# A change to a kernel

A Trainium2 kernel in raw Bass. Each change is traced through the code before it is run; then its result is given, and at the end why.

## The inputs

From the reference program:

~~~python
kernel_name = 'mk_pixart_seq_d4_seqx_r4_d05e4d'
~~~

The reference program's inputs, by name, type and shape:

~~~text
x: float32 [2, 1024, 256]
ctx_1024: float32 [2, 64, 256]
cond_1024: float32 [2, 256]
L0_xcond_Wq: float32 [256, 256]
L0_xcond_bq: float32 [256]
L0_xcond_Wkv: float32 [256, 512]
L0_xcond_bkv: float32 [512]
L0_xcond_Wp: float32 [256, 256]
L0_xcond_bp: float32 [256]
L0_xcond_Wss_q: float32 [256, 512]
L0_xcond_bss_q: float32 [512]
L0_xcond_Wss_kv: float32 [256, 512]
L0_xcond_bss_kv: float32 [512]
L1_xcond_ln_gamma: float32 [256]
L1_xcond_ln_beta: float32 [256]
L1_xcond_Wq: float32 [256, 256]
L1_xcond_Wk: float32 [256, 256]
L1_xcond_Wv: float32 [256, 256]
L1_xcond_router_W: float32 [768, 3]
L1_xcond_router_b: float32 [3]
L1_xcond_e_w1: float32 [3, 768, 512]
L1_xcond_e_b1: float32 [3, 512]
L1_xcond_e_w2: float32 [3, 512, 256]
L1_xcond_e_b2: float32 [3, 256]
L1_xcond_gate_w1: float32 [768, 256]
L1_xcond_gate_b1: float32 [256]
L1_xcond_gate_w2: float32 [256, 256]
L1_xcond_gate_b2: float32 [256]
L1_xcond_out_w: float32 [256, 256]
L1_xcond_out_b: float32 [256]
L2_xcond_W_mod: float32 [256, 1536]
L2_xcond_b_mod: float32 [1536]
L2_xcond_W_qkv: float32 [256, 768]
L2_xcond_b_qkv: float32 [768]
L2_xcond_W_proj: float32 [256, 256]
L2_xcond_b_proj: float32 [256]
L2_xcond_W_qc: float32 [256, 256]
L2_xcond_b_qc: float32 [256]
L2_xcond_W_kvc: float32 [256, 512]
L2_xcond_b_kvc: float32 [512]
L2_xcond_W_cproj: float32 [256, 256]
L2_xcond_b_cproj: float32 [256]
L2_xcond_W_mlp1: float32 [256, 1024]
L2_xcond_b_mlp1: float32 [1024]
L2_xcond_W_mlp2: float32 [1024, 256]
L2_xcond_b_mlp2: float32 [256]
L3_xcond_w_ada: float32 [256, 2304]
L3_xcond_b_ada: float32 [2304]
L3_xcond_w_qkv: float32 [256, 768]
L3_xcond_b_qkv: float32 [768]
L3_xcond_w_so: float32 [256, 256]
L3_xcond_b_so: float32 [256]
L3_xcond_w_q: float32 [256, 256]
L3_xcond_b_q: float32 [256]
L3_xcond_w_kv: float32 [256, 512]
L3_xcond_b_kv: float32 [512]
L3_xcond_w_co: float32 [256, 256]
L3_xcond_b_co: float32 [256]
L3_xcond_w_m1: float32 [256, 2048]
L3_xcond_b_m1: float32 [2048]
L3_xcond_w_m2: float32 [1024, 256]
L3_xcond_b_m2: float32 [256]
~~~

## The kernel

This version passes the check below. Parts that the changes do not touch are left out, as marked.

~~~python
from contextlib import ExitStack
import numpy as np
import concourse.bass as bass
import concourse.mybir as mybir
F32 = mybir.dt.float32
F32R = mybir.dt.float32r
ALU = mybir.AluOpType
ACT = mybir.ActivationFunctionType
X = mybir.AxisListType.X
P = 128
D = 256
KC = D // P
B = 2
L = 1024
T = L // P
NB = 2
TB = T // NB
BLK = TB * P
H = 16
HD = D // H
HC = P // HD
S = 64
SHIFT = 64
E = 3
RH = 512
MC = E * RH // P
HID = 1024
NC_HID = HID // P
TOPK = 16
VS = HD + 1
QK_SCALE = float(HD) ** -0.5
L1_SCALE = float(D) ** -0.5
EPS5, EPS6 = 1e-5, 1e-6
LOWEST = -3.4028234663852886e38
M_SC_Q, M_SH_Q, M_SC_KV, M_SH_KV = 0, 2, 4, 6
M_SH_A, M_SC_A, M_G_A, M_SH_M, M_SC_M, M_G_M = 8, 10, 12, 14, 16, 18
M3_SH_SA, M3_SC_SA, M3_G_SA, M3_SH_CA, M3_SC_CA, M3_G_CA, M3_SH_ML, M3_SC_ML, M3_G_ML = range(20, 38, 2)
N_MOD = 38
M_BG = 38
GATED = (M_G_A, M_G_M, M3_G_SA, M3_G_CA, M3_G_ML)
SCALES = (M_SC_Q, M_SC_KV, M_SC_A, M_SC_M, M3_SC_SA, M3_SC_CA, M3_SC_ML)
M_HB = 48
N_MC = 62
C_BQ0, C_BP0, C_BK0, C_GAMMA, C_BETA, C_GB2, C_OUTB = range(62, 76, 2)
C_BQ2, C_BK2, C_BQC, C_BKC, C_BCP, C_BM1 = 76, 78, 80, 82, 84, 86
C_BQ3, C_BK3, C_BQ3C, C_BK3C, C_BM13 = 94, 96, 98, 100, 102
C_COND = 118
N_COL = 122
N_LN, N_Q, N_RES, N_CA = 8, 3, 8, 3
# ... lines 50 to 56 stand in the diff
LEAD = 22
N_RA = 12 * 16
# ... lines 59 to 64 stand in the diff
        base = (nc.sbuf_base + 63) // 64 * 64
        top = [base]
        def at(name, shape, dt, offset):
            return nc.alloc_sbuf_tensor_at(name, shape, dt, offset=offset)
        def keep(name, shape, dt=F32):
            size = int(np.prod(shape[1:])) * 4
            o = top[0]
            top[0] = o + (size + 31) // 32 * 32
            return at(name, shape, dt, o)
        def region(size):
            o = top[0]
            top[0] += size
            return o
        def sem(name):
            return es.enter_context(nc.semaphore(name))
        ident = keep("ident", [P, P])
        head_mask = keep("head_mask", [P, HC])
        ones_ctx = keep("ones_ctx", [P, 32])
        ones_win = keep("ones_win", [P, 2, 32])
        minus_half = keep("minus_half", [P, TB])
        sel3 = keep("sel3", [E, E, P])
        b2 = keep("b2", [E, D])
        vb2 = keep("vb2", [P, D])
        vb3 = keep("vb3", [P, D])
        rb = keep("rb", [P, E])
        colT = keep("colT", [P, N_COL])
        mod2 = keep("mod2", [P, B, N_MC])
        kT2 = keep("kT2", [P, 3, KC, B, S])
        v_ctx2 = keep("v_ctx2", [P, B, 3, HC, 32])
        kw2 = keep("kw2", [P, KC, B, S])
        N_VW = E * RH + D + E
        vw2 = keep("vw2", [P, B, N_VW])
        rc2 = keep("rc2", [P, B, E])
        mod = keep("mod", [P, N_MC])
        v_ctx = keep("v_ctx", [P, 3, HC, 32])
        kw = keep("kw", [P, KC, S + E])
        kT = keep("kT", [P, 3, KC, S])
        rc = keep("rc", [P, E])
        x = keep("x", [P, T, D])
        hT = keep("hT", [P, NB, KC, BLK])
# ... lines 105 to 117 left out
        RA = region(40 * 1024 + 64)
# ... lines 119 to 123 left out
        def weights(start, items):
            made, o = [], start
            for name, shape in items:
                made.append(at(name, shape, F32, o))
                o += (int(np.prod(shape[1:])) * 4 + 31) // 32 * 32
            return made, o
        (wq0, wp0, w1, w2, wv2, wg1, wg2, wout, wqk2), e0 = weights(RA, [
            ("wq0", [P, KC, D]), ("wp0", [P, KC, D]), ("w1", [P, E, KC, RH]),
            ("w2", [P, MC, D]), ("wv2", [P, KC, D]), ("wg1", [P, KC, D]), ("wg2", [P, KC, D]), ("wout", [P, KC, D]),
            ("wqk2", [P, KC, 2 * D])])
# ... lines 134 to 156 left out
        yT = at("yT", [P, NB, KC, BLK], F32, RF)
        qT = at("qT", [P, NB, KC, BLK], F32, RF + 8 * K1)
        oT = at("oT", [P, NB, KC, BLK], F32, RF + 8 * K1)
        ring = at("ring", [P, 4, BLK], F32, RF + 16 * K1)
        kblk = at("kblk", [P, KC, HC, S], F32, RF + 16 * K1)
        rs = at("rs", [P, BLK], F32, RF + 20 * K1)
# ... lines 163 to 170 left out
        p1T = at("p1T", [P, NB, BLK], F32R, RC2 + 8 * K1)
        p1lo = at("p1lo", [S, NB, BLK], F32R, RF + 8 * K1)
        gT = at("gT", [P, NB, KC, BLK], F32, RC2 + 12 * K1)
        g1 = [at("g1_0", [P, KC, BLK], F32, RC2 + 20 * K1), at("g1_1", [P, KC, BLK], F32, RF + 44 * K1)]
        p1 = at("p1", [P, NB, TB, 2, S], F32, RF + 24 * K1)
        pT = at("pT", [E, NB, BLK], F32, RF + 28 * K1)
        p_bc = at("p_bc", [P, NB, E, BLK], F32, RF + 32 * K1)
        rT = [at("rT_0", [P, KC, BLK], F32, RF + 44 * K1), at("rT_1", [P, KC, BLK], F32, RC2 + 20 * K1)]
        qx = at("qx", [P, 4, L], F32R, RA)
        kx = at("kx", [P, 4, L], F32R, RA + 16 * K1)
        dense = [at(n, [P, L], F32R, o) for n, o in (("q_hi", RC2 + 8 * K1), ("q_lo", RA + 32 * K1),
                                                     ("k_hi", RC2), ("k_lo", RC2 + 4 * K1))]
        v2 = at("v2", [P, T, H * VS + HD], F32, RC2 + 12 * K1)
        pt = at("pt", [P, 8, L], F32, RF + 16 * K1)
        full = [hT[:, qk].rearrange("p c q -> p (c q)") for qk in range(2)]
        accS = at("accS", [P, 2, BLK], F32, RF + 8 * K1)
        w1s = at("w1s", [P, 2, KC, HID], F32R, RA)
        w2s = at("w2s", [P, 2, NC_HID, D], F32R, RA + 16 * K1)
        hs = at("hs", [P, NB, 2, KC, BLK], F32R, RF + 24 * K1)
        gelu = at("gelu", [P, 4, BLK], F32, RA + 32 * K1)
        gelus = [at("gelu_hi", [P, 4, BLK], F32R, RF + 16 * K1), at("gelu_lo", [P, 4, BLK], F32R, RF + 40 * K1)]
        gate3 = [at("gate3_0", [P, 4, BLK], F32, RA), at("gate3_1", [P, 4, BLK], F32, RF + 16 * K1)]
        up3 = [at("up3_0", [P, 4, BLK], F32, RA + 8 * K1), at("up3_1", [P, 4, BLK], F32, RF + 24 * K1)]
# ... lines 194 to 196 left out
        kT3 = at("kT3", [P, NB, KC, BLK], F32, RA + 16 * K1)
        ps = es.enter_context(nc.psum_tensor("ps", [P, 8, 512], F32))
# ... lines 199 to 222 left out
        fill_ld, spread_ld, mrow_ld = sem("fill_ld"), [sem(f"spread_ld{i}") for i in range(4)], [sem("mrow_ld0"), sem("mrow_ld1")]
# ... lines 224 to 227 left out
        v_done, v_ready, v2_clear = sem("v_done"), sem("v_ready"), sem("v2_clear")
        ring_ready, ring_read, hi_ready, lo_ready, full_done, full_ready = (sem(n) for n in (
            "ring_ready", "ring_read", "hi_ready", "lo_ready", "full_done", "full_ready"))
# ... lines 231 to 246 left out
        def load_rows(eng, first, last):
            r = 0
            for i, name in enumerate(vectors):
# ... lines 250 to 262 left out
        def _(sp):
            sp.dma_start(s_ctx[:, :], g["ctx_1024"].rearrange("b s d -> (b s) d")).then_inc(ctx_ld, 16)
            sp.dma_start(ident[:, :], g["c_ident"]).then_inc(ident_ld, 16)
# ... lines 266 to 271 left out
            for tile, name, part in ((s_gev, "L1_xcond_gate_w1", 1), (s_gan, "L1_xcond_gate_w1", 2),
                                     (s_rev, "L1_xcond_router_W", 1), (s_ran, "L1_xcond_router_W", 2)):
                sp.dma_start(tile[:, :, :], rows(g[name][part * D:(part + 1) * D, :])).then_inc(s_l1_ld, 16)
# ... lines 275 to 278 left out
            for tile, name, a, z in ((vb2, "L2_xcond_b_qkv", 2 * D, 3 * D), (vb3, "L3_xcond_b_qkv", 2 * D, 3 * D),
                                     (rb, "L1_xcond_router_b", 0, E)):
                sp.dma_start(tile[:, :], g[name][a:z].unsqueeze(0).broadcast_to([P, z - a])).then_inc(consts_ld, 16)
            for i, name in enumerate(("L0_xcond_bkv", "L2_xcond_b_kvc", "L3_xcond_b_kv")):
                sp.dma_start(s_vb[:, i, :], g[name][D:2 * D].unsqueeze(0).broadcast_to([P, D])).then_inc(consts_ld, 16)
            sp.dma_start(b2[:, :], g["L1_xcond_e_b2"]).then_inc(consts_ld, 16)
            def load_ra():
# ... lines 286 to 288 left out
                sp.dma_start(wqk2[:, :, :], rows(g["L2_xcond_W_qkv"][:, 0:2 * D])).then_inc(ra_ld, 16)
# ... lines 290 to 296 left out
            def load_x0(b):
                sp.dma_start(x[:, 0:TB, :], g["x"][b, SHIFT:SHIFT + BLK, :].rearrange("(t p) d -> p t d", p=P)).then_inc(x_ld[0], 16)
            def sequence(b, more):
                xb = g["x"][b, :, :]
                sp.wait_ge(out_stored[1], b * 48 + 1)
                sp.dma_start(x[:, TB:T - 1, :], xb[SHIFT + BLK:L - SHIFT, :].rearrange("(t p) d -> p t d", p=P)).then_inc(x_ld[1], 16)
                sp.dma_start(x[0:SHIFT, T - 1, :], xb[L - SHIFT:L, :]).then_inc(x_ld[1], 16)
                sp.dma_start(x[SHIFT:P, T - 1, :], xb[0:SHIFT, :]).then_inc(x_ld[1], 16)
                sp.wait_ge(ring_read, b * N_RING + N_RING)
                sp.wait_ge(pv2_done, b * T * NP + T * NP)
# ... lines 307 to 312 left out
                sp.dma_start(ob[SHIFT:SHIFT + BLK, :].rearrange("(t p) d -> p t d", p=P), x[:, 0:TB, :]).then_inc(out_stored[0], 16)
# ... lines 314 to 317 left out
                sp.dma_start(ob[SHIFT + BLK:L - SHIFT, :].rearrange("(t p) d -> p t d", p=P), x[:, TB:T - 1, :]).then_inc(out_stored[1], 16)
                sp.dma_start(ob[L - SHIFT:L, :], x[0:SHIFT, T - 1, :]).then_inc(out_stored[1], 16)
# ... lines 320 to 329 left out
        def _(pe):
# ... lines 331 to 335 left out
            def turn_block(k, src, bank=None):
                bank = 4 * k if bank is None else bank
                for c in range(KC):
                    for t in range(TB):
                        ins = pe.transpose(ps[:, bank + c, t * P:(t + 1) * P], src[:, TB * k + t, c * P:(c + 1) * P], ident[:, :])
# ... lines 341 to 343 left out
            pe.transpose(ps[:, 0, 0:N_COL], s_rows[0:N_COL, :], ident[0:N_COL, 0:N_COL]).then_inc(set_pe, 1)
            pe.wait_ge(set_dve, 1)
            for v in range(3):
                for c in range(KC):
                    ins = pe.transpose(ps[:, 1 + v, c * P:(c + 1) * P], s_xh[:, v, c * P:(c + 1) * P], ident[:, :])
            ins.then_inc(set_pe, 1)
            def as_rows(bank, w512, cond):
                for c in range(KC):
                    for i, w in enumerate(w512):
                        ins = pe.matmul(ps[32 * i:32 * i + 32, bank, 0:w.shape[2]], cond[:, c, :], w[:, c, :], start=c == 0, stop=c == KC - 1)
                ins.then_inc(mrow_done, 1)
            def as_columns(bank, r, w512):
                for q in range(4):
                    n = 32 * sum(w.shape[2] > P * q for w in w512)
                    ins = pe.transpose(ps[:, bank, q * P:q * P + n], s_mrow[r][0:n, q * P:(q + 1) * P], ident[0:n, 0:n])
# ... lines 359 to 380 left out
            for i in range(KC):
                for j in range(KC):
                    ins = pe.transpose(ps[:, 6, (j * KC + i) * P:(j * KC + i + 1) * P], s_q1[:, i, j * P:(j + 1) * P], ident[:, :])
# ... lines 384 to 399 left out
            for i, (bank, w) in enumerate(((3, s_kv0), (6, s_kvc), (7, s_kv3))):
# ... lines 401 to 426 left out
            with pe.Fori(0, B) as b:
# ... lines 428 to 430 left out
                def query(i, k, ln_i, w):
                    pe.wait_ge(hT_ready, b * (2 * N_LN + 2) + ln_i + k + 1)
                    linear(4 * k + 2, w, 0, hT[:, k])
                    linear(4 * k + 3, w, 1, hT[:, k]).then_inc(q_done, 1)
                def residual(i, k, turn, w=None, o_wait=None, src=oT, bank=None):
# ... lines 436 to 440 left out
                    else:
                        bank = 4 * k if bank is None else bank
                        pe.wait_ge(yT_ready, b * 2 * N_RES + 2 * i + k + 1)
                        for t in range(TB):
                            for c in range(KC):
                                ins = pe.transpose(ps[:, bank + t // 2, t % 2 * D + c * P:t % 2 * D + (c + 1) * P],
                                                   yT[:, k, c, t * P:(t + 1) * P], ident[:, :])
                        ins.then_inc(y_turned, 1)
                def context_attention(i, norm, col, wq, step, w):
# ... lines 450 to 461 left out
                    def turn(t):
# ... lines 463 to 465 left out
                        for j in range(HC):
                            ins = pe.transpose(ps[:, 4 + j // 4, j % 4 * P:(j % 4 + 1) * P], prob[:, t % 2, j * P:(j + 1) * P], ident[:, :])
# ... lines 468 to 477 left out
                    def turn_outputs(t):
# ... lines 479 to 481 left out
                        for c in range(KC):
                            ins = pe.transpose(ps[:, 7, t % 2 * D + c * P:t % 2 * D + (c + 1) * P], o_tok[:, t % 2, c * P:(c + 1) * P], ident[:, :])
# ... lines 484 to 509 left out
                def evidence_scores(k):
                    pe.wait_ge(hT_ready, b * (2 * N_LN + 2) + 2 + k + 1)
                    for t in range(TB):
                        for c in range(KC):
                            ins = pe.matmul(ps[:, 4 * k + 3, t * (S + E):(t + 1) * (S + E)], hT[:, k, c, t * P:(t + 1) * P], kw[:, c, :],
                                            start=c == 0, stop=c == KC - 1)
                    ins.then_inc(p1s_done, 1)
                def gate_tokens(k):
                    for m in range(KC):
                        for c in range(KC):
                            pe.matmul(ps[:, 4 * k + 1 + m, :], wg1[:, c, m * P:(m + 1) * P], hT[:, k, c, :], start=c == 0, stop=False)
                def turn_evidence(k):
                    pe.wait_ge(p1_ready, b * NB + k + 1)
                    pe.sem_inc(passed, 1)
                    for t in range(TB):
                        ins = pe.transpose(ps[:, 4 * k, t * P:(t + 1) * P], p1[:, k, t, :, :].rearrange("p a s -> p (a s)"), ident[:, :])
# ... lines 526 to 551 left out
                for k in range(NB):
                    pe.wait_ge(lg_ready, b * NB + k + 1)
                    pe.sem_inc(passed, 1)
                    for t in range(TB):
                        ins = pe.transpose(ps[0:E, 4 * k + 3, t * P:(t + 1) * P], lg[:, k, t, :], ident[:, :])
# ... lines 557 to 574 left out
                for k in range(NB):
# ... lines 576 to 578 left out
                    for m in range(MC + 2):
                        n = k * MC + m
                        if m < MC:
# ... lines 582 to 584 left out
                            for c in range(KC):
                                pe.matmul(ps[:, bank, :], w1[:, m // 4, c, m % 4 * P:(m % 4 + 1) * P], hT[:, k, c, :], start=c == 0, stop=False)
# ... lines 587 to 598 left out
                            ln(2, 0, bank=4)
                def values(k):
                    pe.wait_ge(hT_ready, b * (2 * N_LN + 2) + 4 + k + 1)
                    for t in range(TB):
                        for c in range(KC):
                            ins = pe.matmul(ps[:, 4 * k + 2 + t // 2, t % 2 * D:(t % 2 + 1) * D], hT[:, k, c, t * P:(t + 1) * P],
                                            wv2[:, c, :], start=c == 0, stop=c == KC - 1)
                    ins.then_inc(v_done, 1)
                values(0)
                routed_out(1)
                linear(0, wqk2, 0, hT[:, 0])
                pe.wait_ge(v_ready, b * NB + 1)
                linear(2, wqk2, KC, hT[:, 0])
                residual(1, 1, True)
                ln(2, 1)
                uses, keys = [0], [0]
                entry_of = {}
                def take():
                    n = uses[0]
                    uses[0] += 1
                    if n >= 2:
                        pe.wait_ge(ring_read, b * N_RING + n - 1)
                    return 2 * (n % 2)
                def take_key():
                    n = keys[0]
                    keys[0] += 1
                    if n >= 3:
                        pe.wait_ge(st_read, b * N_KEY + n - 2)
                    return 4 + n % 3
                def queries_keys(c, qk, bank, blocks=range(NB)):
                    for k in blocks:
                        ins = linear(bank + k, wqk2, qk * KC + c, hT[:, k])
                    return ins
                def query_scores(p, u):
                    e, t = 1 - u % 2, u // 2
                    r = slice(64 * e, 64 * e + 3 * HD)
                    bank = take()
                    for half in range(2):
# ... lines 637 to 642 stand in the diff
                    pe.transpose(ps[0:4 * T, bank, 0:P], mhl[:, p % 2, :, :, :].rearrange("p e i t -> p (e i t)").bitcast(F32), ident[:, :]).then_inc(st_ready, 1)
                def key_scores(p, u, half):
                    kc, e = u // 2, u % 2
                    r = slice(64 * e, 64 * e + KA)
                    bank = take_key()
                    entry_of[2 * T * p + u] = keys[0]
                    pe.matmul(ps[:, bank, :], kx[r, p % 4, kc * P:(kc + 1) * P], qx[r, p % 4, half * 512:(half + 1) * 512],
                              start=True, stop=True).then_inc(st_ready, 1)
                def weigh_values(w, part):
                    p, kc = w // T, w % T
                    pe.wait_ge(st_read, b * N_KEY + entry_of[2 * w + 1])
                    if kc == 0 and part == 0 and p >= 1:
                        pe.wait_ge(acc_read, b * NP + p)
                    for e in range(2):
                        for half in range(2):
                            o, q = 32 * (2 * e + half), part * BLK // 2
                            ins = pe.matmul(ps[o:o + 32, 7, q:q + BLK // 2], v2[:, kc, VS * (2 * p + e):VS * (2 * p + e) + 32],
                                            pt[:, (2 * kc + e) % 8, half * BLK + q:half * BLK + q + BLK // 2], start=kc == 0 and part == 0, stop=kc == T - 1 and part == 1)
                    if part == 1:
                        ins.then_inc(pv2_done, 1)
                def finish(p):
                    bank = take()
                    pe.wait_ge(acc_read, b * NP + p + 1)
                    for j in range(TB):
                        ins = pe.transpose(ps[:, bank, j * P:(j + 1) * P], accS[:, p % 2, j * P:(j + 1) * P], ident[:, :])
                    ins.then_inc(ring_ready, 1)
                pe.wait_ge(hT_ready, b * (2 * N_LN + 2) + 6)
                for qk in range(2):
                    queries_keys(0, qk, take(), (1,)).then_inc(ring_ready, 1)
                values(1)
                queries_keys(1, 0, 4)
# ... lines 674 to 705 stand in the diff
                    pe.wait_ge(ring_read, b * N_RING + N_RING)
                    turn_block(k, xhat).then_inc(ot_turned, 1)
                pe.wait_ge(rc1_ld, 9 * 16)
                for k in range(NB):
                    residual(2, k, False, wproj, (hT_ready, b * (2 * N_LN + 2) + 6 + k + 1), hT)
                for k in range(NB):
                    residual(2, k, True)
                context_attention(1, 3, 8, wqc, 3, wcp)
                TERMS = ((0, 0), (1, 0), (0, 1))
                n0 = b * 2 * NC_HID
                def hidden_features(k, m):
                    for wp, sp in TERMS:
                        if m == 0 and sp == 1:
                            pe.wait_ge(hs_lo, b * NB + k + 1)
                        for c in range(KC):
                            ins = pe.matmul(ps[:, m % 4, :], w1s[:, wp, c, m * P:(m + 1) * P], hs[:, k, sp, c, :],
                                            start=(wp, sp, c) == (0, 0, 0), stop=(sp, c) == (1, KC - 1))
                    ins.then_inc(h2_done, 1)
                def hidden_out(k, m):
                    for j in range(KC):
                        for wp, sp in TERMS:
                            ins = pe.matmul(ps[:, 4 + 2 * k + j, :], w2s[:, wp, m, j * P:(j + 1) * P], gelus[sp][:, m % 4, :],
                                            start=m == 0 and (wp, sp) == (0, 0), stop=m == NC_HID - 1 and sp == 1)
                    ins.then_inc(w22_done, 1)
                pe.wait_ge(w_split, b * 2 + 2)
                for k in range(NB):
                    pe.wait_ge(hT_ready, b * (2 * N_LN + 2) + 10 + k + 1)
                    for m in range(NC_HID + 2):
                        n = k * NC_HID + m
                        if m < NC_HID:
                            if n >= 4:
                                pe.wait_ge(h2_ready, n0 + n - 3)
                            hidden_features(k, m)
                        if m >= 2:
                            pe.wait_ge(h2_lo, n0 + n - 1)
                            hidden_out(k, m - 2)
                        if k == 0 and m == 1:
                            residual(3, 1, True, bank=6)
# ... lines 744 to 749 left out
                def window_queries_keys(k):
                    pe.wait_ge(hT_ready, b * (2 * N_LN + 2) + 12 + k + 1)
                    for m in range(2 * KC):
                        ins = linear(4 * k + m, wqkv3, m, hT[:, k])
                    ins.then_inc(qk3_done, 1)
                def window_v(k):
                    pe.wait_ge(qk3_ready, b * NB + k + 1)
                    for t in range(TB):
                        for c in range(KC):
                            ins = pe.matmul(ps[:, 4 * k + t // 2, t % 2 * D:(t % 2 + 1) * D], hT[:, k, c, t * P:(t + 1) * P],
# ... lines 760 to 777 left out
                def window_turn(u):
# ... lines 779 to 784 left out
                    for j in range(HC):
                        ins = pe.transpose(ps[:, 4 + j // 4, j % 4 * P:(j % 4 + 1) * P], prob[:, u % 2, j * P:(j + 1) * P], ident[:, :])
                    ins.then_inc(wp_turned, 1)
                def window_values(u):
# ... lines 789 to 792 left out
                    for part in range(2):
                        for odd in range(2):
                            for j in range(4):
                                h = 2 * j + odd
                                lhsT = v3[:, t, HC * c + h, :] if part == 0 else ones_win[:, odd, :]
                                ins = pe.matmul(ps[32 * j:32 * j + 32, 6 + u % 2, part * P:(part + 1) * P], lhsT, wprobT[:, u % 2, h, :],
# ... lines 799 to 828 left out
                def top_turn(t):
# ... lines 830 to 834 left out
                    for half in range(2):
                        if half and t:
                            pe.wait_ge(to_ready, t0 + t)
                        for j in range(4):
                            ins = pe.transpose(ps[:, 2 + half, j * P:(j + 1) * P], prob3[:, t % 3, (4 * half + j) * P:(4 * half + j + 1) * P], ident[:, :])
# ... lines 840 to 845 left out
                def top_turn_outputs(t):
                    pe.wait_ge(to_ready, t0 + t + 1)
                    for c in range(KC):
                        ins = pe.transpose(ps[:, 2, c * P:(c + 1) * P], o_tok[:, t % 2, c * P:(c + 1) * P], ident[:, :])
                    ins.then_inc(to_turned, 1)
                n0 = b * NB * NC_HID
                def up(n):
# ... lines 853 to 859 left out
                    linear(4, w3a, m, hT[:, k]).then_inc(h3_done, 1)
                    linear(5, w3a, NC_HID + m, hT[:, k]).then_inc(h3_done, 1)
# ... lines 862 to 927 left out
        def _(act):
# ... lines 929 to 951 left out
            for r, parts in enumerate((((P, 0, 512),), ((P, 0, 512),), ((64, 0, 256), (32, 256, 512)), ((P, 0, 256), (96, 256, 512)))):
# ... lines 953 to 972 left out
            with act.Fori(0, B) as b:
                act.wait_ge(begun, b + 1)
                def ln(i, k, cols, bank=None):
                    bank = 4 * k if bank is None else bank
                    act.wait_ge(ln_turned, b * 2 * N_LN + 2 * i + k + 1)
                    for c in range(KC):
                        if cols is None:
                            ins = act.activation(hT[:, k, c, :], ps[:, bank + c, :], ACT.Copy)
                        else:
                            table, scale, bias = cols
                            ins = affine(hT[:, k, c, :], ps[:, bank + c, :], table[:, scale + c:scale + c + 1], table[:, bias + c:bias + c + 1])
# ... lines 984 to 1081 left out
                def high_parts(c, qk):
                    if c == 0:
                        act.wait_ge(ring_ready, u0 + qk + 1)
                        affine(dense[2 * qk][:, :], ps[:, 2 * qk:2 * qk + 2, :].rearrange("p a q -> p (a q)"), 1.0,
                               colT[:, C_BQ2 + (C_BK2 - C_BQ2) * qk:C_BQ2 + (C_BK2 - C_BQ2) * qk + 1]).then_inc(hi_ready, 1)
                    else:
                        act.activation(dense[2 * qk][:, :], full[qk], ACT.Copy).then_inc(hi_ready, 1)
                def next_key():
                    n = keys[0]
                    keys[0] += 1
                    act.wait_ge(st_ready, b * N_KEY + n + 1)
                    return 4 + n % 3
                def maximum_rows(p):
                    act.activation(mxT[:, p % 2, :], ps[0:4 * T, next_key(), 0:P], ACT.Copy).then_inc(st_read, 1)
                def probabilities(p, u):
                    for half in range(2):
                        n = 2 * T * p + u
                        bank = next_key()
                        if u % 2 == 0 and half == 0 and n >= 8:
                            act.wait_ge(pv2_done, b * T * NP + n // 2 - 3)
                        act.activation(pt[:, u % 8, half * 512:(half + 1) * 512], ps[:, bank, :], ACT.Exp, scale=QK_SCALE).then_inc(st_read, 1)
                def outputs(p):
                    act.wait_ge(pv2_done, b * T * NP + T * p + T)
                    if p >= 2:
                        act.wait_ge(ring_ready, u0 + turned[p - 2])
                    act.activation(accS[:, p % 2, :], ps[:, 7, :], ACT.Copy).then_inc(acc_read, 1)
                for qk in range(2):
                    high_parts(0, qk)
                act.wait_ge(full_done, b + 1)
                for qk in range(2):
                    col = (C_BQ2, C_BK2)[qk] + 1
                    ins = affine(full[qk], ps[:, 4 + 2 * qk:6 + 2 * qk, :].rearrange("p a q -> p (a q)"), 1.0, colT[:, col:col + 1])
                ins.then_inc(full_ready, 1)
                act.wait_ge(full_ready, b + 1)
                for i in range(4):
                    act.wait_ge(spread_ld[i], b * 2 * N_SPR + N_SPR)
                for qk in range(2):
                    high_parts(1, qk)
                scored = 2
                for n in range(-LEAD, UNITS):
                    (p, u), m = divmod(n, 2 * T), n + LEAD
                    q, at_m = divmod(m, 2 * T)
                    if m < UNITS:
                        scored += 1
                    if n >= 0:
# ... lines 1127 to 1133 stand in the diff
                        turned[p - 1] = scored
                outputs(NP - 1)
                for k in range(NB):
                    act.wait_ge(ot_turned, b * NB + k + 1)
                    for c in range(KC):
                        ins = act.activation(hT[:, k, c, :], ps[:, 4 * k + c, :], ACT.Copy)
                    ins.then_inc(hT_ready, 1)
                for k in range(NB):
                    act.wait_ge(y_done, b * 12 + 4 + k + 1)
                    residual(k, 4 * k + 2, M_G_A, mod[:, M_BG:M_BG + KC])
                context_attention(1, 3, None, C_BQC, 6, None, colT[:, C_BCP:C_BCP + KC], 4, (mod, M_SC_M, M_SH_M))
                n0 = b * NB * NC_HID
                def mlp_out(done, k, scale, bias):
                    act.wait_ge(done, n0 + k * NC_HID + NC_HID)
                    residual(k, 4 + 2 * k, scale, bias)
                for n in range(NB * NC_HID):
                    act.wait_ge(h2_done, n0 + n + 1)
                    if n >= 4:
                        act.wait_ge(w22_done, n0 + n - 3)
                    m = n % NC_HID
                    for dst in (gelus[0], gelu):
                        ins = act.activation(dst[:, n % 4, :], ps[:, n % 4, :], ACT.Gelu_apprx_tanh, bias=colT[:, C_BM1 + m:C_BM1 + m + 1])
                    ins.then_inc(h2_ready, 1)
                    if n == 5:
                        ln(4, 1, (mod, M_SC_M, M_SH_M), 6)
                    if n == NC_HID + 1:
                        mlp_out(w22_done, 0, M_G_M, mod[:, M_BG + 2:M_BG + 2 + KC])
                    if n == NC_HID + 7:
                        ln(5, 0, (mod, M3_SC_SA, M3_SH_SA), 4)
                mlp_out(w22_done, 1, M_G_M, mod[:, M_BG + 2:M_BG + 2 + KC])
                def window_queries_keys(k):
                    act.wait_ge(qk3_done, b * NB + k + 1)
                    for m in range(KC):
                        affine(qT[:, k, m, :], ps[:, 4 * k + m, :], 1.0, colT[:, C_BQ3 + m:C_BQ3 + m + 1])
                    for m in range(KC):
                        ins = affine(kT3[:, k, m, :], ps[:, 4 * k + KC + m, :], 1.0, colT[:, C_BK3 + m:C_BK3 + m + 1])
                    ins.then_inc(qk3_ready, 1)
                window_queries_keys(0)
# ... lines 1172 to 1273 left out
        def _(dve):
# ... lines 1275 to 1285 left out
            for v in range(2):
                dve.tensor_scalar(s_xh[:, v, :], s_ctx[:, :], s_st[:, 6:7], s_st[:, 10 + v:11 + v], ALU.subtract, ALU.mult)
# ... lines 1288 to 1306 left out
            for i, m in enumerate(GATED):
# ... lines 1308 to 1326 left out
            for m in range(KC):
                for i, (bank, slot, col) in enumerate(((0, m, C_BK0), (0, KC + m, C_BKC), (1, m, C_BK3C))):
# ... lines 1329 to 1335 left out
            for i, bank in enumerate((3, 6, 7)):
                for b in range(B):
                    for odd in range(2):
                        r = slice(S * odd, S * odd + S)
                        ins = dve.tensor_tensor(v_ctx2[r, b, i, :, HD * odd:HD * odd + HD],
                                                ps[r, bank, b * D:(b + 1) * D].rearrange("p (j c) -> p j c", c=2 * HD)[:, :, HD * odd:HD * odd + HD],
                                                s_vb[r, i, :].rearrange("p (j c) -> p j c", c=2 * HD)[:, :, HD * odd:HD * odd + HD], ALU.add)
# ... lines 1343 to 1347 left out
            with dve.Fori(0, B) as b:
# ... lines 1349 to 1358 left out
                def normalise(i, k):
                    dve.wait_ge(rstd_ready, b * 2 * N_LN + 2 * i + k + 1)
                    for t in range(TB):
                        ins = dve.tensor_scalar(xhat[:, TB * k + t, :], x[:, TB * k + t, :], mv[:, k, t, 0:1], rstd[:, k, t:t + 1], ALU.subtract, ALU.mult)
# ... lines 1363 to 1376 left out
                def build_keys(i):
# ... lines 1378 to 1380 left out
                    dve.tensor_copy(vx[:, :, 0:2 * HD], v_ctx[:, i, :, :])
                    dve.tensor_copy(vx[:, :, 2 * HD:], ones_ctx[:, :].unsqueeze(1).broadcast_to([P, HC, 64 - 2 * HD])).then_inc(kblk_ready, 1)
                def outputs(t, bank, u0, done, turned, ready):
# ... lines 1384 to 1386 left out
                    link(dve.reciprocal(r, o[:, :, 2 * HD:2 * HD + 2]))
                    if t >= 2:
                        dve.wait_ge(turned, u0 + t - 1)
                    dve.tensor_tensor(o_tok[:, t % 2, :].rearrange("p (j a d) -> p j a d", j=HC, a=2), o[:, :, 0:2 * HD].rearrange("p j (a d) -> p j a d", a=2),
                                      r.unsqueeze(3).broadcast_to([P, HC, 2, HD]), ALU.mult).then_inc(ready, 1)
                def context_attention(i, step):
# ... lines 1393 to 1395 left out
                    def centre(t):
# ... lines 1397 to 1400 left out
                        dve.tensor_tensor(prob[:, t % 2, :].rearrange("p (h s) -> p h s", s=S), heads(t),
                                          mx[:, t % 2, :].unsqueeze(2).broadcast_to([P, H, S]), ALU.subtract).then_inc(s_read, 1)
# ... lines 1403 to 1434 left out
                def evidence_centre(k):
# ... lines 1436 to 1438 left out
                    dve.tensor_tensor(p1[:, k, :, 0, :], sc, r1m[:, k, :].unsqueeze(2).broadcast_to([P, TB, S]), ALU.subtract).then_inc(p1_sub, 1)
# ... lines 1440 to 1446 left out
                def evidence_lo(k):
                    dve.wait_ge(p1T_hi, b * NB + k + 1)
                    dve.tensor_tensor(p1lo[:, k, :], ps[0:S, 4 * k, :], p1T[0:S, k, :].bitcast(F32), ALU.subtract).then_inc(p1T_ready, 1)
# ... lines 1450 to 1456 left out
                for k in range(NB):
# ... lines 1458 to 1462 left out
                    dve.tensor_tensor(lg[:, k, :, :], lg[:, k, :, :], rm[:, k, :].unsqueeze(2).broadcast_to([P, TB, E]), ALU.subtract).then_inc(lg_sub, 1)
# ... lines 1464 to 1475 left out
                def add_v2(k):
                    dve.wait_ge(v_done, b * NB + k + 1)
                    for j in range(2):
                        t = TB * k + 2 * j
                        ins = dve.tensor_tensor(v2[:, t:t + 2, 0:H * VS].rearrange("p t (h d) -> p t h d", d=VS)[:, :, :, 0:HD], ps[:, 4 * k + 2 + j, :].rearrange("p (t h d) -> p t h d", t=2, d=HD),
                                                vb2[:, :].rearrange("p (h d) -> p h d", d=HD).unsqueeze(1).broadcast_to([P, 2, H, HD]), ALU.add)
# ... lines 1482 to 1505 left out
                def low_parts(qk):
                    dve.wait_ge(hi_ready, b * 2 * KC + qk + 1)
                    col = (C_BQ2, C_BK2)[qk]
                    dve.scalar_tensor_tensor(dense[2 * qk + 1][:, :], place(), colT[:, col:col + 1], dense[2 * qk][:, :].bitcast(F32),
                                             ALU.add, ALU.subtract).then_inc(ring_read, 1)
# ... lines 1511 to 1513 left out
                def maxima(p):
                    dve.wait_ge(ring_read, u0 + uses[0])
                    link(dve.tensor_copy(mhl[:, p % 2, :, 0, :], mm[:, p % 2, :, :]))
                    dve.tensor_tensor(mhl[:, p % 2, :, 1, :], mm[:, p % 2, :, :], mhl[:, p % 2, :, 0, :].bitcast(F32), ALU.subtract).then_inc(mt_ready, 1)
                def finish(p):
                    acc = place()[:, 0:BLK].rearrange("p (j e h c) -> p j e h c", j=TB, e=2, h=2)
                    link(dve.reciprocal(fr[:, p % 2, :, :].rearrange("p j (e h) -> p j e h", h=2), acc[:, :, :, :, HD]))
                    for half in range(2):
                        ins = dve.tensor_tensor(xhat[:, half * TB:(half + 1) * TB, 2 * HD * p:2 * HD * (p + 1)].rearrange("p t (e d) -> p t e d", d=HD),
                                                acc[:, :, :, half, 0:HD],
                                                fr[:, p % 2, :, :].rearrange("p j (e h) -> p j e h", h=2)[:, :, :, half].unsqueeze(3).broadcast_to([P, TB, 2, HD]), ALU.mult)
                    ins.then_inc(ring_read, 1)
                for qk in range(2):
                    low_parts(qk)
                add_v2(1)
                for n in range(-LEAD, UNITS):
                    (p, u), m = divmod(n, 2 * T), n + LEAD
                    q, at_m = divmod(m, 2 * T)
                    if m < UNITS:
# ... lines 1533 to 1537 left out
                finish(NP - 1)
# ... lines 1539 to 1543 left out
                def tokens_lo(k):
                    dve.wait_ge(hT_ready, b * (2 * N_LN + 2) + 10 + k + 1)
                    dve.tensor_tensor(hs[:, k, 1, :, :], hT[:, k, :, :], hs[:, k, 0, :, :].bitcast(F32), ALU.subtract).then_inc(hs_lo, 1)
                def hidden_lo(n):
                    dve.wait_ge(h2_ready, n0 + n + 1)
                    dve.tensor_tensor(gelus[1][:, n % 4, :], gelu[:, n % 4, :], gelus[0][:, n % 4, :].bitcast(F32), ALU.subtract).then_inc(h2_lo, 1)
# ... lines 1550 to 1566 left out
                def add_v3(k):
                    dve.wait_ge(v3_done, b * NB + k + 1)
                    for j in range(2):
                        t = TB * k + 2 * j
                        for odd in range(2):
                            o = HD * odd
                            ins = dve.tensor_tensor(
                                v3[:, t:t + 2, :, :].rearrange("p t (j o) d -> p t j o d", o=2)[:, :, :, odd, o:o + HD],
                                ps[:, 4 * k + j, :].rearrange("p (t j d) -> p t j d", t=2, d=2 * HD)[:, :, :, o:o + HD],
                                vb3[:, :].rearrange("p (j d) -> p j d", d=2 * HD)[:, :, o:o + HD].unsqueeze(1).broadcast_to([P, 2, H // 2, HD]), ALU.add)
                    ins.then_inc(v3_ready, 1)
                w0 = b * N_UNIT
                def window_centre(u):
# ... lines 1580 to 1584 left out
                    dve.tensor_tensor(prob[:, u % 2, :].rearrange("p (h s) -> p h s", s=P), sc,
                                      mx[:, u % 2, 0:HC].unsqueeze(2).broadcast_to([P, HC, P]), ALU.subtract).then_inc(ws_read, 1)
# ... lines 1587 to 1706 left out
        def _(pool):
# ... lines 1708 to 1713 left out
            with pool.Fori(0, B) as b:
                def ln(i, blocks=range(NB)):
                    for k in blocks:
                        pool.wait_ge(ve_ready, b * 2 * N_LN + 2 * i + k + 1)
                        pool.tensor_tensor(rstd[:, k, :], ve[:, k, :], minus_half[:, :], ALU.pow).then_inc(rstd_ready, 1)
                ln(0)
                pool.tensor_copy(vw[:, :], vw2[:, b, :]).then_inc(vw_hi, 1)
                pool.wait_ge(vw_hi, b + 1)
                pool.tensor_tensor(vw[S:2 * S, :], vw2[S:2 * S, b, :], vw[S:2 * S, :].bitcast(F32), ALU.subtract).then_inc(vw_ready, 1)
                pool.wait_ge(vw_ready, b + 1)
                ln(1)
                ln(2)
                def spread(p):
                    if p == 0:
                        pool.wait_ge(ring_read, b * N_RING + 2)
                    if p == NP // 2:
                        pool.wait_ge(lo_ready, b * 2 + 2)
                    if p >= 4:
                        pool.wait_ge(st_ready, b * N_KEY + 4 * T * (p - 3) + p - 2)
                    if p == 0 or p >= 4:
                        pool.sem_inc(passed, 1)
                    for qk, wide in enumerate((qx, kx)):
                        for e in range(2):
                            r = 32 * (p % 4) + HD * e
                            for i, part in enumerate(((0, 1, 0), (0, 0, 1))[qk]):
                                pool.dma_start(wide[64 * e + HD * i:64 * e + HD * (i + 1), p % 4, :], dense[2 * qk + part][r:r + HD, :]).then_inc(spread_ld[p % 4], 16)
                def maximum_rows(p):
                    pool.wait_ge(st_read, b * N_KEY + key_entries(p))
                    pool.sem_inc(passed, 1)
                    for e in range(2):
                        for i in range(2):
                            r = 64 * e + 3 * HD + i
                            o = (2 * e + i) * T
                            pool.dma_start(qx[r:r + 1, p % 4, :].rearrange("r (t c) -> r t c", c=P), mxT[o:o + T, p % 2, :]).then_inc(mrow_ld[p % 2], 16)
                pool.wait_ge(h1_done, b * NB * MC + NB * MC)
                pool.wait_ge(w2_done, b * NB * MC + NB * MC)
                pool.wait_ge(y_turned, b * 2 * N_RES + 4)
                pool.sem_inc(passed, 1)
                pool.memset(v2[:, :, H * VS:], 0.0)
                pool.memset(v2[:, :, 0:H * VS].rearrange("p t (h d) -> p t h d", d=VS)[:, :, :, HD:VS], 1.0).then_inc(v2_clear, 1)
                for p in range(3):
# ... lines 1755 to 1768 stand in the diff
                pool.wait_ge(pv2_done, b * T * NP + T * NP)
                pool.sem_inc(passed, 1)
                pool.wait_ge(rc1_ld, 9 * 16)
                for i, (parts, w) in enumerate(((w1s, wm1), (w2s, wm2))):
                    pool.tensor_copy(parts[:, 0, :, :], w[:, :, :]).then_inc(w_hi, 1)
                    pool.wait_ge(w_hi, b * 2 + i + 1)
                    pool.tensor_tensor(parts[:, 1, :, :], w[:, :, :], parts[:, 0, :, :].bitcast(F32), ALU.subtract).then_inc(w_split, 1)
                ln(4)
                ln(5, (0,))
                pool.wait_ge(h2_done, b * NB * NC_HID + NB * NC_HID)
                pool.sem_inc(passed, 1)
                pairs = v3[:, :, :, :].rearrange("p t (j o) d -> p (t j) o d", o=2)
                pool.memset(pairs[:, :, 0, HD:2 * HD], 0.0)
                pool.memset(pairs[:, :, 1, 0:HD], 0.0).then_inc(v3_clear, 1)
                ln(5, (1,))
                u0 = b * N_UNIT
                for u in range(N_UNIT):
                    t, c = u // KC, u % KC
                    if u % N_UNIT in (0, N_UNIT // 2):
                        pool.wait_ge(qk3_ready, b * NB + t // TB + 1)
                    if u >= 2:
                        pool.wait_ge(ws_ready, u0 + u - 1)
                    pool.tensor_tensor(wkblk[:, u % 2, :, :], kT3[:, t // TB, c, t % TB * P:(t % TB + 1) * P].unsqueeze(1).broadcast_to([P, HC, P]),
                                       head_mask[:, :].unsqueeze(2).broadcast_to([P, HC, P]), ALU.mult).then_inc(wk_ready, 1)
                ln(6)
                t0 = b * T
                def centre(t):
                    pool.wait_ge(top_marked, t0 + t + 1)
                    sc = prob3[:, t % 3, :].rearrange("p (h s) -> p h s", s=S)
                    pool.tensor_tensor(sc, sc, m8[:, t % 2, :, 0].unsqueeze(2).broadcast_to([P, H, S]), ALU.subtract).then_inc(top_sub, 1)
                for t in range(6):
                    centre(t)
                ln(7, (0,))
                centre(6)
                centre(7)
                ln(7, (1,))
def constants():
    row = np.arange(P)
    head_mask = (row[:, None] // HD == np.arange(HC)).astype(np.float32)
    ones_ctx = (row[:, None] // S == np.arange(64 - 2 * HD)).astype(np.float32)
# ... lines 1809 to 1815 stand in the diff
            "c_ones_win": ones_win, "c_fill": fill, "c_sel3": sel3}
def kernel(**inputs):
    import concourse.bacc as bacc
    from concourse.bass_utils import run_bass_kernel_spmd
    arrays = {n: np.ascontiguousarray(np.asarray(a)) for n, a in inputs.items()}
    arrays.update(constants())
    nc = bacc.Bacc("TRN2", target_bir_lowering=False, num_devices=1)
    handles = {n: nc.dram_tensor(f"in_{n}_dram", a.shape, mybir.dt.from_np(a.dtype), kind="ExternalInput") for n, a in arrays.items()}
    out = nc.dram_tensor("out_0_dram", (B, L, D), F32, kind="ExternalOutput")
    build(nc, out.ap(), {n: h.ap() for n, h in handles.items()})
    if not nc.is_finalized():
        nc.finalize()
    result = run_bass_kernel_spmd(nc, [{f"in_{n}_dram": a for n, a in arrays.items()}], core_ids=[0])
    return np.asarray(result.results[0]["out_0_dram"])
~~~

## The check

Each version is built for the chip and then run in the instruction-level simulator with its race detector on. The run must end, and the outputs must be finite and agree with the reference within bounds. A version can fail by a data race, a semaphore race, a deadlock, NaN or inf, wrong values, a read of memory that it has not written, or a refusal by the build. The simulator fills memory that was never written with NaN and refuses most reads of bytes that still belong to an earlier tile.

## Change 1, to the kernel above

~~~diff
--- before.py
+++ after.py
@@ -50,7 +50,7 @@
 NP = H // 2
 N_RING = 2 + H * T + NP
 N_KEY = 4 * T * NP + NP
-KA = 3 * HD + 2
+KA = 4 * HD
 N_SPR = 12 * 16
 N_MROW = 4 * 16
 UNITS = H * T
@@ -59,6 +59,11 @@
 N_UNIT = T * KC
 def key_entries(p):
     return 2 * max(0, 2 * T * (p + 1) + 2 - LEAD) + p + 1
+def bursts_of(n):
+    u = n % (2 * T)
+    if n < 4 or u == 4:
+        return ()
+    return {5: (n - 5,), 6: (n - 5,), 7: (n - 5, n - 4)}.get(u, (n - 4,))
 def build(nc, out, g):
     es = ExitStack()
     with es:
@@ -637,6 +642,8 @@
                         ins = pe.matmul(ps[:, bank + half, :], qx[r, p % 4, t * P:(t + 1) * P], kx[r, p % 4, half * 512:(half + 1) * 512],
                                         start=True, stop=True)
                     ins.then_inc(ring_ready, 1)
+                def keep_busy():
+                    pe.matmul(ps[:, 7, 0:D], ident[:, :], vb2[:, :], start=True, stop=True)
                 def turn_maxima(p):
                     bank = take_key()
                     pe.wait_ge(mt_ready, b * NP + p + 1)
@@ -674,32 +681,33 @@
                 pe.wait_ge(v_ready, b * NB + NB)
                 queries_keys(1, 1, 6).then_inc(full_done, 1)
                 pe.wait_ge(v2_clear, b + 1)
+                pe.wait_ge(full_ready, b + 1)
                 for n in range(-LEAD, UNITS):
                     (p, u), m = divmod(n, 2 * T), n + LEAD
                     q, at_m = divmod(m, 2 * T)
                     if n >= 0:
                         if n == 0:
-                            pe.wait_ge(fill_ld, b * 32 + 32)
+                            pe.wait_ge(fill_ld, b * 64 + 64)
                         if u == 0:
                             pe.wait_ge(mrow_ld[p % 2], b * N_MROW * NP // 2 + N_MROW * (p // 2 + 1))
                         key_scores(p, u, 0)
+                    if n < 0:
+                        keep_busy()
                     if m < UNITS:
                         if at_m == 0:
                             pe.wait_ge(spread_ld[q % 4], b * 2 * N_SPR + N_SPR * (q // 4 + 1))
                         query_scores(q, at_m)
                     if n >= 0:
                         key_scores(p, u, 1)
-                    if n >= 4:
-                        weigh_values((n - 4) // 2, n % 2)
+                    for i in bursts_of(n):
+                        weigh_values(i // 2, i % 2)
                     if at_m == 1 and 1 <= q <= NP:
-                        if q == 1:
-                            pe.wait_ge(full_ready, b + 1)
                         turn_maxima(q - 1)
                     if u == 13 and p >= 1:
                         finish(p - 1)
-                for w in (T * NP - 2, T * NP - 1):
-                    for part in range(2):
-                        weigh_values(w, part)
+                for n in range(UNITS, UNITS + 4):
+                    for i in bursts_of(n):
+                        weigh_values(i // 2, i % 2)
                 finish(NP - 1)
                 assert uses == [N_RING] and keys == [N_KEY]
                 for k in range(NB):
@@ -1127,7 +1135,7 @@
                         probabilities(p, u)
                     if at_m == 1 and 1 <= q <= NP:
                         maximum_rows(q - 1)
-                    if u == 4 and p >= 1:
+                    if u == 3 and p >= 1:
                         outputs(p - 1)
                     if u == 13 and p >= 1:
                         scored += 1
@@ -1755,14 +1763,16 @@
                     spread(p)
                 pool.wait_ge(v_done, b * NB + NB)
                 pool.sem_inc(passed, 1)
-                for e in range(2):
-                    pool.dma_start(kx[64 * e + 3 * HD:64 * e + KA, :, :], g["c_fill"]).then_inc(fill_ld, 16)
+                for i, wide in enumerate((qx, kx)):
+                    for e in range(2):
+                        pool.dma_start(wide[64 * e + 3 * HD:64 * e + KA, :, :], g["c_fill"][i]).then_inc(fill_ld, 16)
                 spread(3)
-                for qk in range(2):
-                    pool.wait_ge(hi_ready, b * 2 * KC + 2 + qk + 1)
-                    pool.tensor_tensor(dense[2 * qk + 1][:, :], full[qk], dense[2 * qk][:, :].bitcast(F32), ALU.subtract).then_inc(lo_ready, 1)
                 for p in range(NP):
                     maximum_rows(p)
+                    if p == 0:
+                        for qk in range(2):
+                            pool.wait_ge(hi_ready, b * 2 * KC + 2 + qk + 1)
+                            pool.tensor_tensor(dense[2 * qk + 1][:, :], full[qk], dense[2 * qk][:, :].bitcast(F32), ALU.subtract).then_inc(lo_ready, 1)
                     if p >= 1 and p + 3 < NP:
                         spread(p + 3)
                 ln(3)
@@ -1809,7 +1819,8 @@
     ones_win = np.zeros((P, 2, 2 * HD), np.float32)
     ones_win[:, 0, :HD] = 1
     ones_win[:, 1, HD:] = 1
-    fill = np.full((2, 4, L), -1, np.float32)
+    fill = np.zeros((2, HD, 4, L), np.float32)
+    fill[1, 0:2] = -1
     sel3 = np.zeros((E, E, P), np.float32)
     sel3[np.arange(E), np.arange(E)] = 1
     return {"c_ident": np.eye(P, dtype=np.float32), "c_head_mask": head_mask, "c_ones_ctx": ones_ctx,
~~~

### Trace

1. Hunks, in order.
   - `KA` goes from 50 to 64, and `bursts_of(n)` is new.
   - PE gets `keep_busy`: a write of bank 7, columns 0:256, from `ident` and `vb2`.
   - The PE loop waits `full_ready` before the loop instead of before `turn_maxima(0)`. The `fill_ld` target becomes b*64+64. The bursts come from `bursts_of`.
   - ACT runs `outputs(p-1)` at u == 3 instead of 4.
   - Pool's fill now writes rows 48:64 and 112:128 of both `qx` and `kx`, all four slots. The `lo_ready` block moves behind `maximum_rows(0)`.
   - `c_fill` becomes (2, 16, 4, 1024), zero except -1 in `fill[1, 0:2]`.

2. Shapes and values of the fill. `wide[64 * e + 3 * HD:64 * e + KA, :, :]` is [16, 4, 1024], as is `g["c_fill"][i]`. Four DMAs of 16 give 64 per sequence, matching `b * 64 + 64`. In `key_scores`, rows 48 and 49 multiply the max rows in `qx` by -1 in `kx`, and rows 50:64 multiply 0 by 0. Both sides are written, so no NaN enters. K = 64 at start partition 0 or 64 is legal.

3. Does the fill hit live weights? `qx` spans RA to RA+16K: wq0 (2K), wp0 (2K), w1 (12K). Pool waited for `h1_done`, `w2_done` and `y_turned` before the spreads into the same region. `kx` spans RA+16K to RA+32K: w2, wv2, wg1. The `v_done` wait precedes the fill. The old fill and spreads used those same waits for their bytes, and the last w1 and wv2 reads are exactly what `h1_done` and `v_done` count. That closes.

4. `keep_busy`: who else touches bank 7 while n < 0? `values(1)` wrote banks 6 and 7, and `v_ready` at b*NB+NB covers DVE's read. `queries_keys(1, 1, 6)` wrote 6 and 7; ACT's affine reads them and increments `full_ready`, now awaited before the loop. `take` uses banks 0 to 3 and `take_key` 4 to 6. The first burst carries `start` on all four 32-partition quadrants, and the Trainium skill's PSUM page says this clears the bank's bits there, so the dummy product is overwritten. `vb2` was read by DVE's `add_v2` before `v_ready`, so it has landed. Both operands are fp32 in SBUF. No fault.

5. Could the earlier `full_ready` wait hang? ACT reaches it after two `ring_ready` values and `full_done`, all issued by PE before the wait. No cycle.

6. Bursts by hand.
   - n=4: none. n=5: 0. n=6: 1. n=7: 2, 3. n=8: 4. n=15: 11. n=16 to 19: 12 to 15.
   - n=20: none. n=21: 16. n=22: 17. n=23: 18, 19. The tail n=128 to 131 gives 124 to 127.
   - Every index appears once, in order. `entry_of[2 * w + 1]` for n=7, w=1 is entry_of[3], already set.

7. ACT's `outputs(0)` at n=19 waits `pv2_done` 8, which burst 15 raises at PE's n=19. That burst needs only st_read for unit 15, which ACT passed. Burst 16 at n=21 waits acc_read 1, given at ACT's n=19. For `pt` reuse, n=10 waits pv2_done 2 (burst 3, n=7) and n=24 waits 9 (burst 17, n=22). `turned[p-3]` is set at u=13 two periods before its use by `outputs(p-1)`. The last `outputs(NP-1)` follows all bursts. No hang and no early overwrite of `accS`.

8. The moved `lo_ready` block. `maximum_rows(0)` waits st_read at key_entries(0) = 2*max(0, 16+2-22)+1 = 1. That comes from ACT's maximum row copy at m=17, after `turn_maxima(0)`, which needs spreads 0 and 1. `spread(4)` waits `lo_ready` b*2+2 and is issued at p=1, after the block. PE first needs it at m=64. The low parts still wait on `hi_ready`, behind ACT's wait for all four spread semaphores. This is ordered.

9. The fill now writes `qx` rows 48, 49, 112 and 113. Who else writes them? `maximum_rows(p)`: r = 64*e + 48 + i, `pool.dma_start(qx[r:r + 1, p % 4, :]...)`. For p=0 these are the same bytes as slot 0 of the fill, so landing order matters: a late fill would zero the maxima. Before the change the fill touched only `kx`, so the pair is new.

10. Which wait puts the fill's completion before that DMA? `fill_ld` is awaited only by PE at n == 0 (m=22). `maximum_rows(0)` is issued after ACT's copy at m=17, fed by PE's transpose at m=17, both ahead of the `fill_ld` wait. Pool does not wait for `fill_ld`. PE's waits before then are spread_ld[0] at m=0 and spread_ld[1] at m=16, both for DMAs issued before the fill. Hence no wait on the fill's own semaphore lies between the writes.

11. Does an indirect path close it? ACT waits `spread_ld[3]` before `high_parts(1, qk)`, and `spread(3)` is issued after the fill on the same Pool queue. The Trainium skill's DMA page says a semaphore increment is a strongly ordered write behind earlier writes of that SDMA engine, and that all 16 engines post one for a software-generated DMA. On silicon this may bring the fill in first. The same page, however, says DMAs through one engine or queue are not ordered and names the completion semaphore as the ordering available. A detector that follows semaphores sees none from the fill. The same holds for slot 1, whose `maximum_rows(1)` waits key_entries(1) = 2*(32+2-22)+2 = 26. That comes after n=0, where PE has passed `fill_ld`, so only p=0 is exposed.

12. Weighing. Bursts, banks, counts and the relocated Pool work all close. The standing fault is the unordered double write of `qx` rows 48, 49, 112 and 113 in slot 0, by the fill and by the first maximum rows. It exists on every schedule as a missing edge, even where the landing order happens to be right. A detected data race is the forecast. The doubt is whether the checker credits queue order through `spread_ld[3]`; if it does, nothing else found here would stop the version.

Verdict before the run: it fails with a data race (chance of passing: 36 in 100).

### Result

The version passed the check. It also gave the right result on a Trainium2 chip.

## Why change 1 passed

A near version failed with a data race:

~~~text
PsumBankConflict: PSUM bank conflict (core 0): Activation READ(ps) and the earlier PE WRITE(ps) both use PSUM bank 7, partitions 0-31, and nothing orders them: the earlier instruction is PE instruction #638 and engine Activation is only synchronized with PE instructions through #637.
Prior Instruction I-1231 :  PE Matmult wait:S[v2_clear]>=R[PE_tmp_465] out=[dt.float32@ps_set+3584:[[4096, 128], [1, 256]]] in=[dt.float32@hT_72_set+1024:[[2048, 128], [1, 256]], dt.float32@wqk2_94_set:[[1024, 128], [1, 128]]] start_tensor_calc=True stop_tensor_calc=True tile_size=(128, 128) tile_position=(0, 0) 
[cut]
~~~

From that version to this one:

~~~diff
--- before.py
+++ after.py
@@ -644,5 +644,5 @@
                     ins.then_inc(ring_ready, 1)
                 def keep_busy():
-                    pe.matmul(ps[:, 7, 0:BLK // 2], wqk2[:, 0, 0:P], hT[:, 1, 0, 0:BLK // 2], start=True, stop=True)
+                    pe.matmul(ps[:, 7, 0:D], ident[:, :], vb2[:, :], start=True, stop=True)
                 def turn_maxima(p):
                     bank = take_key()
@@ -682,4 +682,5 @@
                 queries_keys(1, 1, 6).then_inc(full_done, 1)
                 pe.wait_ge(v2_clear, b + 1)
+                pe.wait_ge(full_ready, b + 1)
                 for n in range(-LEAD, UNITS):
                     (p, u), m = divmod(n, 2 * T), n + LEAD
@@ -702,6 +703,4 @@
                         weigh_values(i // 2, i % 2)
                     if at_m == 1 and 1 <= q <= NP:
-                        if q == 1:
-                            pe.wait_ge(full_ready, b + 1)
                         turn_maxima(q - 1)
                     if u == 13 and p >= 1:
~~~

The easiest place to break is `keep_busy`, which writes `ps[:, 7, 0:D]` while n < 0. Just before the loop, ACT's affine for qk=1 reads `ps[:, 6:8, :]`. The printed `pe.wait_ge(full_ready, b + 1)` before the loop orders the two, because that affine raises `full_ready`.

The near version waited for `full_ready` only at q == 1, after several `keep_busy` writes. Its message names PE #638, waiting on `v2_clear` and writing at `ps_set+3584` (7 × 512, bank 7), against an Activation read synchronized only through #637. #637 is likely the matmul carrying `full_done`. The rule is in the message and in the Trainium skill's PSUM page: two engines on one bank and quadrant need an order.

The near `keep_busy` also read `hT[:, 1, 0, ...]`, part of `full[1]`, which the same affine writes. `ident` and `vb2` avoid that; its effect alone was not run.

The fill and `maximum_rows(0)` both write `qx` rows 48, 49, 112 and 113 in slot 0. `spread(3)` follows the fill on Pool's queue, and ACT awaits the full `spread_ld[3]` before its maximum-row copy raises `st_read`, which Pool awaits. The DMA page makes each increment a strongly ordered write and has all 16 engines post it for a software-generated DMA.

The trace in hindsight. Step 12 went wrong: "It exists on every schedule as a missing edge". Step 11 had already found the edge and then set it aside, assuming that a detector "sees none from the fill". Nothing printed showed that.

The warning cited in step 11 concerns a DMA issued behind another with no semaphore wait. Here Pool issues `maximum_rows(0)` only after `st_read`, behind ACT's wait for the full `spread_ld[3]`. All 12 DMAs of `spread(3)`, 192 counts, come after the fill. The DMA page says a strongly ordered increment lands only after every earlier write of its engine, and that the software path posts on all 16 whatever the shape. That closes the pair, and all of it could be read before the run. Step 10's point that no wait on `fill_ld` lies between the two writes is true but does not decide.

Step 4 closed the bank 7 risk with the right line. The counts in steps 6 to 8 recount correctly.

To carry over. When a fill DMA newly overlaps a later DMA's rows, check for a full wait on a later DMA of the same software queue before calling it unordered. When filler matmuls enter a PSUM bank, find the wait on its last reader before the first of them.
